# A change to a kernel

A Trainium2 kernel in raw Bass. Each change is traced through the code before it is run; then its result is given, and at the end why.

## The inputs

From the reference program:

~~~python
kernel_name = 'mk_decoder_postln_d2_seqx_r8_b56b14'
~~~

The reference program's inputs, by name, type and shape:

~~~text
x: float32 [4, 512, 128]
ctx_1024: float32 [4, 77, 128]
mask_BxSxS2_bf0: bool [4, 512, 77]
mask_Bx1xSxS2_ik1: int32 [4, 1, 512, 77]
L0_attn_in_proj_weight: float32 [384, 128]
L0_attn_in_proj_bias: float32 [384]
L0_attn_rel_pos_keys: float32 [33, 128]
L0_attn_out_w: float32 [128, 128]
L0_attn_out_b: float32 [128]
L0_xattn_Wq: float32 [128, 128]
L0_xattn_Wk: float32 [128, 128]
L0_xattn_Wv: float32 [128, 128]
L0_xattn_Wo: float32 [128, 128]
L0_ffn_ln_g: float32 [128]
L0_ffn_ln_b: float32 [128]
L0_ffn_bn_g: float32 [128]
L0_ffn_bn_b: float32 [128]
L0_ffn_bn_mean: float32 [128]
L0_ffn_bn_var: float32 [128]
L0_ffn_Wr: float32 [128, 8]
L0_ffn_br: float32 [8]
L0_ffn_W_down: float32 [8, 128, 64]
L0_ffn_b_down: float32 [8, 64]
L0_ffn_W_up: float32 [8, 64, 128]
L0_ffn_b_up: float32 [8, 128]
L1_attn_Wq: float32 [128, 128]
L1_attn_bq: float32 [128]
L1_attn_Wk: float32 [128, 128]
L1_attn_bk: float32 [128]
L1_attn_Wv: float32 [128, 128]
L1_attn_bv: float32 [128]
L1_attn_Wproj: float32 [16, 128]
L1_attn_log_bandwidth: float32 [16]
L1_xattn_WQ_w: float32 [128, 128]
L1_xattn_WQ_b: float32 [128]
L1_xattn_WK_w: float32 [128, 128]
L1_xattn_WK_b: float32 [128]
L1_xattn_WV_w: float32 [128, 128]
L1_xattn_WV_b: float32 [128]
L1_xattn_WO_w: float32 [128, 128]
L1_xattn_WO_b: float32 [128]
L1_ffn_ln1_w: float32 [2, 128]
L1_ffn_ln1_b: float32 [2, 128]
L1_ffn_ln2_w: float32 [2, 128]
L1_ffn_ln2_b: float32 [2, 128]
L1_ffn_wq: float32 [2, 128, 128]
L1_ffn_wk: float32 [2, 128, 128]
L1_ffn_wv: float32 [2, 128, 128]
L1_ffn_wo: float32 [2, 128, 128]
L1_ffn_bq: float32 [2, 128]
L1_ffn_bk: float32 [2, 128]
L1_ffn_bv: float32 [2, 128]
L1_ffn_bo: float32 [2, 128]
L1_ffn_gate_w: float32 [2, 128, 8]
L1_ffn_gate_b: float32 [2, 8]
L1_ffn_e_w1: float32 [2, 8, 128, 512]
L1_ffn_e_b1: float32 [2, 8, 512]
L1_ffn_e_w2: float32 [2, 8, 512, 128]
L1_ffn_e_b2: float32 [2, 8, 128]
~~~

## The kernel

This version passes the check below. Parts that the changes do not touch are left out, as marked.

~~~python
from contextlib import ExitStack
import numpy as np
import concourse.bass as bass
from concourse import mybir
F32 = mybir.dt.float32
BF16 = mybir.dt.bfloat16
I32 = mybir.dt.int32
U8 = mybir.dt.uint8
ALU = mybir.AluOpType
ACT = mybir.ActivationFunctionType
AX = mybir.AxisListType.X
B, S, D = 4, 512, 128
H, HD = 16, 8
T = S // 128
K2 = 77
E = 8
# ... lines 17 to 32 stand in the diff
     "x1_q", "x1_k", "x1_v", "x1_o", "s0_q", "s0_k", "s0_v", "s0_o", "s1_q", "s1_k", "s1_v", "s1_o"])}
C = {n: i for i, n in enumerate(
    ["a_q", "a_k", "ln_g", "ln_b", "bn_g", "bn_b", "bn_mean", "bn_var", "b_q", "b_k", "x1_q", "x1_k",
# ... lines 36 to 48 stand in the diff
    with ExitStack() as ctx:
        def sb(name, shape, dt=F32):
            return ctx.enter_context(nc.sbuf_tensor(f"sb_{name}", shape, dt))
        named = {}
        phase = ctx.enter_context(ExitStack())
        def sem(name):
            if name not in named:
                named[name] = phase.enter_context(nc.semaphore(name))
            return named[name]
        def after(p, name, count):
            return sem(f"{p[0]}_{name}"), count + (FIRST_LAYER[p[0]].get(name, 1) if p[1] == "1" else 0)
# ... lines 60 to 66 left out
        general = ctx.enter_context(nc.psum_tensor("general", [128, 2, 512], F32))
        scores = ctx.enter_context(nc.psum_tensor("scores", [128, 2, 1536], F32))
        def bank(i):
            return scores[:, i // 3, (i % 3) * 512:(i % 3) * 512 + 512]
        w = sb("w", [128, len(W), 128])
        cols = sb("cols", [128, len(C)])
        rows = sb("rows", [128, len(R), 128])
# ... lines 74 to 86 stand in the diff
        wdown = sb("wdown", [128, E, HH])
        bdown = sb("bdown", [HH, E])
# ... lines 89 to 93 left out
        half = sb("half", [128, T])
# ... lines 95 to 97 left out
        xb = sb("xb", [128, T, 128])
        r = sb("r", [128, T, 128])
        nrm = sb("nrm", [128, T, 128])
# ... lines 101 to 104 left out
        rstd = sb("rstd", [128, T])
# ... lines 106 to 143 stand in the diff
        zb = sb("zb", [128, 128])
        lg = sb("lg", [128, 10, T, E])
        lm = sb("lm", [128, 10, T])
        wds = sb("wds", [128, HH])
# ... lines 148 to 169 stand in the diff
        ckd = nc.dram_tensor("ck_scratch", (2, 3, 128, K2), BF16).ap()
# ... lines 171 to 179 left out
        def over_tiles(row):
            return row.unsqueeze(1).to_broadcast([128, T, 128])
        with nc.Block() as block:
            loads = [(w, A["w"]), (cols, A["cols"]), (gates, A["gates"]), (wproj, A["wproj"]),
                     (relcol, A["relcol"]), (ident, A["ident"]), (blk, A["blk"]), (tri, A["tri"]),
# ... lines 185 to 191 stand in the diff
                    sp.dma_start(dst[:], src).then_inc(sem("p_loaded"), 16)
                for dst, src, n in spread:
                    sp.dma_start(dst[:], src).then_inc(sem("p_loaded"), 16)
            n_loads = 16 * (len(loads) + len(spread))
# ... lines 196 to 211 stand in the diff
            def _(act):
                act.wait_ge(sem("p_negabs"), 1)
                nc.scalar.activation(bw[:, 2, :], bw[:, 1, :], ACT.Exp).then_inc(sem("p_exp"), 1)
                act.wait_ge(sem("p_exp"), 1)
                nc.scalar.activation(bw[:, 3, :], bw[:, 2, :], ACT.Ln, bias=1.0).then_inc(sem("p_ln"), 1)
# ... lines 217 to 250 left out
        def norm_pool(pool, chain, n):
            pool.wait_ge(sem("ln_stats"), n + 1)
            chain(nc.gpsimd.tensor_scalar(var[:], mv[:, :, 1], EPS, None, ALU.add))
            nc.gpsimd.tensor_tensor(rstd[:], var[:], half[:], ALU.pow).then_inc(sem("ln_rstd"), 1)
        def turn(dst, src):
# ... lines 256 to 261 stand in the diff
                                     start=True, stop=True)
# ... lines 263 to 265 left out
        def split(engine, chain, part, res, src):
            chain(engine.tensor_copy(part[0], src))
# ... lines 268 to 273 stand in the diff
            with nc.Block() as block:
# ... lines 275 to 393 left out
                    .then_inc(sem("cv"), 1)
        def context_scalar(act):
            act.wait_ge(sem("cx_turned"), 1)
            nc.scalar.activation(cxt[:], bank(0)[:, 0:K2], ACT.Copy).then_inc(sem("cxt"), 1)
            act.wait_ge(sem("ck"), 1)
            nc.scalar.activation(ck32[:, 0, :], bank(1)[:, 0:K2], ACT.Copy).then_inc(sem("ck32"), 1)
# ... lines 400 to 409 stand in the diff
                split(nc.gpsimd, chain, [ckpart[:, j, i, :] for i in range(3)], ckres[:, j, :], ck32[:, j, :])\
# ... lines 411 to 426 stand in the diff
        def stack_sync(sp, p, what, scratch, part, stack, which):
            sp.wait_ge(*after(p, f"{what}_split", 1))
            sp.dma_start(scratch.rearrange("i p n -> p i n"), part[:]).then_inc(sem(f"{p[0]}_{what}_parked"), 16)
            sp.wait_ge(*after(p, f"{what}_parked", 16))
            for c, pair in enumerate(PAIRS):
# ... lines 432 to 465 stand in the diff
            turn(general[:, 0, :], x).then_inc(sem(f"{p[0]}_turned"), 1)
            pe.wait_ge(*after(p, "ft", 1))
            nc.tensor.matmul(general[:, 1, :], weight(f"{p}_q"), ft[:], start=True, stop=True)\
# ... lines 469 to 476 stand in the diff
            for t in range(T):
                if t >= 2:
                    pe.wait_ge(*after(p, "maxed", t - 1))
                for g in range(3):
                    h0 = g * CROSS_PER_BANK
                    nh = min(CROSS_PER_BANK, H - h0)
                    at = g * 512
# ... lines 484 to 486 left out
                    for h in range(h0, h0 + nh):
                        i = nc.tensor.matmul(scores[:, t % 2, at:at + K2], qs[0:KP, h, t * 128:(t + 1) * 128],
# ... lines 489 to 522 stand in the diff
            act.wait_ge(*after(p, "turned", 1))
            nc.scalar.activation(ft[:], general[:, 0, :], ACT.Copy).then_inc(sem(f"{p[0]}_ft"), 1)
# ... lines 525 to 545 stand in the diff
                for g in range(3):
                    h0 = g * CROSS_PER_BANK
                    nh = min(CROSS_PER_BANK, H - h0)
# ... lines 549 to 551 left out
                i.then_inc(sem(f"{p[0]}_maxed"), 1)
            dve.wait_ge(*after(p, "maxed", T))
# ... lines 554 to 591 stand in the diff
            pe.wait_ge(sem("f_zb"), 1)
            nc.tensor.matmul(general[:, 1, 0:E], zb[:], gates[:, 0, :], start=True, stop=True)\
# ... lines 594 to 647 left out
        def bump_tensor(pe, n):
# ... lines 649 to 653 left out
            project_tokens(bank(1), ft, weight("b_v")).then_inc(sem("b_v"), 1)
# ... lines 655 to 659 left out
            pe.wait_ge(sem("b_vb"), 1)
            pe.wait_ge(sem("b_zk_ready"), 1)
            for h in range(H + 1):
                if h < H:
                    if h >= 2:
                        pe.wait_ge(sem("b_dist"), h - 1)
                    nc.tensor.matmul(bank(h % 2), selb[:, h, :], zpart[:], start=True, stop=True)\
                        .then_inc(sem("b_spread"), 1)
# ... lines 668 to 679 stand in the diff
            act.wait_ge(sem("b_k"), 1)
            nc.scalar.activation(k32[:], general[:, 1, :], ACT.Identity, bias=col("b_k")).then_inc(sem("b_k32"), 1)
            act.wait_ge(sem("b_q"), 1)
            nc.scalar.activation(q32[:], bank(0), ACT.Identity, bias=col("b_q")).then_inc(sem("b_q32"), 1)
            act.wait_ge(sem("b_zk_ready"), 1)
            for h in range(H):
                act.wait_ge(sem("b_spread"), h + 1)
                if h >= 2:
                    act.wait_ge(sem("b_hat"), h - 1)
# ... lines 689 to 705 stand in the diff
                                    ALU.mult).then_inc(sem("b_zk_ready"), 1)
            for h in range(H):
                dve.wait_ge(sem("b_dist"), h + 1)
                if h >= 2:
# ... lines 710 to 723 stand in the diff
            pe.wait_ge(sem("ln_done"), n)
            turn(general[:, 0, :], nrm).then_inc(sem(f"{p[0]}_turned"), 1)
            pe.wait_ge(*after(p, "ft", 1))
            nc.tensor.matmul(general[:, 1, :], weight(f"{p}_q"), ft[:], start=True, stop=True)\
                .then_inc(sem(f"{p[0]}_q"), 1)
            nc.tensor.matmul(bank(0), weight(f"{p}_k"), ft[:], start=True, stop=True).then_inc(sem(f"{p[0]}_k"), 1)
# ... lines 730 to 770 stand in the diff
            act.wait_ge(*after(p, "turned", 1))
            nc.scalar.activation(ft[:], general[:, 0, :], ACT.Identity, bias=col(f"{p}_b"), scale=col(f"{p}_g"))\
                .then_inc(sem(f"{p[0]}_ft"), 1)
            act.wait_ge(*after(p, "q", 1))
            nc.scalar.activation(q32[:], general[:, 1, :], ACT.Identity, bias=sc[:, 1 + l:2 + l], scale=SCALE)\
# ... lines 776 to 816 stand in the diff
        def moe_tensor(pe, l, n):
            p = f"m{l}"
            pe.wait_ge(sem("ln_done"), n)
            turn(general[:, 0, :], nrm).then_inc(sem(f"{p[0]}_turned"), 1)
# ... lines 821 to 920 left out
        def moe_pick_sync(sp):
            sp.wait_ge(sem("m1_pick"), 1)
            for j in range(2):
# ... lines 924 to 926 left out
                sp.dma_start(b1p[:, j, :], A["b1"][1, :, bass.ds(e, 1), :].rearrange("p a n -> p (a n)"))\
# ... lines 928 to 934 stand in the diff
                def _(sp):
# ... lines 936 to 938 left out
                    stack_sync(sp, "x1", "q", qd[1], qpart, qs, 0)
                    max_sync(sp, "x1")
# ... lines 941 to 947 stand in the diff
                        .then_inc(sem("stored"), 16)
# ... lines 949 to 970 left out
                    moe_scalar(act, 1)
# ... lines 972 to 978 stand in the diff
                    def with_bias(name, ready, p):
# ... lines 980 to 993 left out
                def _(dve):
# ... lines 995 to 1001 stand in the diff
# ... lines 1002 to 1011 left out
def lay_out(i):
    def t(a):
        return np.ascontiguousarray(np.transpose(a))
# ... lines 1015 to 1029 left out
    rows = [ipb[2 * D:], i["L0_attn_out_b"], i["L1_attn_bv"], i["L1_xattn_WV_b"], i["L1_xattn_WO_b"]]
# ... lines 1031 to 1038 left out
    for part in range(3):
        for h in range(H):
            sel[part * 32 + h, h] = 1
    def all_parts(a, n):
        return np.broadcast_to(np.concatenate(a).reshape(1, n), (128, n))
    m0 = i["mask_BxSxS2_bf0"]
    m1 = i["mask_Bx1xSxS2_ik1"][:, 0]
    out = {
        "x": i["x"], "ctx": i["ctx_1024"], "mask0": m0, "mask0t": np.transpose(m0, (0, 2, 1)),
        "mask1": m1, "mask1t": np.transpose(m1, (0, 2, 1)),
# ... lines 1049 to 1055 stand in the diff
        "rev": np.broadcast_to(np.arange(E, 0, -1).astype(np.float32), (128, E)),
# ... lines 1057 to 1075 left out
~~~

## The check

Each version is built for the chip and then run in the instruction-level simulator with its race detector on. The run must end, and the outputs must be finite and agree with the reference within bounds. A version can fail by a data race, a semaphore race, a deadlock, NaN or inf, wrong values, a read of memory that it has not written, or a refusal by the build. The simulator fills memory that was never written with NaN and refuses most reads of bytes that still belong to an earlier tile.

## Change 1, to the kernel above

~~~diff
--- before.py
+++ after.py
@@ -17,16 +17,17 @@
 DFF = 512
 NB = DFF // 128
 HH = 64
-V1 = HD + 1
 SCALE = float(HD) ** -0.5
 EPS = 1e-5
 BIG = 1e30
 REL = 16
 PAIRS = [(0, 0), (0, 1), (1, 0), (1, 1), (0, 2), (2, 0)]
 KP = HD * len(PAIRS)
-KM = KP + 3
-STRIP = [0, 512, 1024, 896]
-STRIPS = 1280
+MROW = 64
+KM = MROW + 3
+GROUP = 4
+VW = 2 * GROUP * HD
+G = H // GROUP
 CROSS_PER_BANK = 6
 W = {n: i for i, n in enumerate(
     ["a_q", "a_k", "a_v", "a_o", "x0_q", "x0_k", "x0_v", "x0_o", "b_q", "b_k", "b_v",
@@ -36,13 +37,19 @@
      "s0_g", "s0_b", "s0_q", "s0_k", "m0_g", "m0_b", "s1_g", "s1_b", "s1_q", "s1_k", "m1_g", "m1_b"])}
 R = {n: i for i, n in enumerate(
     ["a_v", "a_o", "b_v", "x1_v", "x1_o", "s0_v", "s0_o", "s1_v", "s1_o"])}
-JOBS = [(t, h, 4 // (t + 1) or 1) for t in range(T) for h in range(0, H, 4 // (t + 1) or 1)]
+MAX_BANKS = [(t, h, GROUP // (t + 1) or 1) for t in range(T) for h in range(0, GROUP, GROUP // (t + 1) or 1)]
+PAIR_BANKS = [[(0, 0, 0)], [(0, 1, 0), (0, 3, 384)], [(1, 0, 0)], [(1, 1, 0), (1, 3, 384)], [(0, 2, 0), (1, 2, 256)]]
+KEY_BANKS = [[(2 * pair + h, kb, at) for h, kb, at in b] for pair in range(H // 2) for b in PAIR_BANKS]
+PER_GROUP = len(KEY_BANKS) // G
+RING = 4
+SLOTS = 8
 STACKED = 16 * len(PAIRS)
 FIRST_LAYER = {
-    "x": {"xb": 0, "q_parked": 16, "q_stacked": STACKED, "tok_scores": T, "maxed": T, "mstacked": 48, "key_scores": H,
+    "x": {"att": G, "xb": 0, "q_parked": 16, "q_stacked": STACKED, "tok_scores": T, "maxed": T, "mstacked": 48, "key_scores": H,
           "probs": H, "pv": H},
-    "s": {"q_parked": 16, "q_stacked": STACKED, "k_parked": 16, "k_stacked": STACKED, "tok_scores": len(JOBS),
-          "maxed": len(JOBS), "mstacked": 48, "key_scores": H, "probs": H, "pv": H},
+    "s": {"att": G, "q_parked": 16, "q_stacked": STACKED, "k_parked": 16, "k_stacked": STACKED,
+          "tok_scores": G * len(MAX_BANKS), "maxed": G * len(MAX_BANKS), "mstacked": 48 * G, "mparts": G,
+          "mturned": G, "mrows": G, "key_scores": len(KEY_BANKS), "probs": len(KEY_BANKS), "pv": len(KEY_BANKS)},
     "m": {"up": E * NB, "hid": E * NB, "down": E + 1, "acc": E + 1},
 }
 def build(nc, A, out):
@@ -74,13 +81,12 @@
         gates = sb("gates", [128, 3, E])
         gate_rows = sb("gate_rows", [128, 3, E])
         wproj = sb("wproj", [128, H])
-        bw = sb("bw", [128, 6, H])
+        bw = sb("bw", [128, 6, H + 1])
         relcol = sb("relcol", [128, 7])
         ident = sb("ident", [128, 128])
         identb = sb("identb", [128, 128], BF16)
         blk = sb("blk", [128, H])
         rel = sb("rel", [128, 7, H])
-        tri = sb("tri", [128, 2, 128])
         trib = sb("trib", [128, 2, 128], BF16)
         selb = sb("selb", [96, H, 128], BF16)
         rev = sb("rev", [128, E])
@@ -106,38 +112,34 @@
         ft = sb("ft", [128, S])
         q32 = sb("q32", [128, S])
         k32 = sb("k32", [128, S])
-        qres = sb("qres", [128, S])
-        kres = sb("kres", [128, S])
         qpart = sb("qpart", [128, 3, S], BF16)
         kpart = sb("kpart", [128, 3, S], BF16)
-        qs = sb("qs", [64, H, S], BF16)
-        ks = sb("ks", [64, H, S], BF16)
-        v9 = sb("v9", [128, T, H, V1])
+        qs = sb("qs", [KM, H, S], BF16)
+        ks = sb("ks", [KM, H, S], BF16)
+        values = sb("values", [128, T, H, VW])
         rmax = sb("rmax", [128, T, H])
         negmax = sb("negmax", [128, T, H])
-        mres = sb("mres", [H, S])
-        mpart = sb("mpart", [H, 3, S], BF16)
-        recip = sb("recip", [128, T * H, 1])
+        mres = sb("mres", [128, T, H])
+        mparts = sb("mparts", [128, T, 3, H], BF16)
+        mrows = sb("mrows", [3 * H, 2, S], BF16)
+        recip = sb("recip", [128, S])
         att = sb("att", [128, T, 128])
         cx = sb("cx", [K2, 128])
         cxt = sb("cxt", [128, K2])
         ck32 = sb("ck32", [128, 2, K2])
         ckres = sb("ckres", [128, 2, K2])
         ckpart = sb("ckpart", [128, 2, 3, K2], BF16)
-        cks = sb("cks", [64, 2, H, K2], BF16)
-        cv9 = sb("cv9", [K2, 2, H, V1])
+        cks = sb("cks", [KM, 2, H, K2], BF16)
+        cvalues = sb("cvalues", [K2, 2, H, VW])
         mask0 = sb("mask0", [128, T, K2], U8)
         mask0t = sb("mask0t", [K2, S], U8)
         mask1 = sb("mask1", [128, T, K2], I32)
         mask1t = sb("mask1t", [K2, S], I32)
         cbias = sb("cbias", [128, 2, T, K2], BF16)
-        cbiast = sb("cbiast", [K2, 2, S], BF16)
+        cbiast = sb("cbiast", [K2, S], BF16)
         shut = sb("shut", [128, T, K2])
-        shutt = sb("shutt", [K2, S])
+        opent = sb("opent", [K2, S])
         anyshut = sb("anyshut", [128, T])
-        e0 = sb("e0", [128, T * H, 1])
-        full9 = sb("full9", [128, T * H, V1])
-        u9 = sb("u9", [128, T * H, V1])
         sm = sb("sm", [128, T, 4, H])
         smx = sb("smx", [128, T, H])
         zsum = sb("zsum", [128, 4])
@@ -148,22 +150,26 @@
         bds = sb("bds", [HH, 1])
         wus = sb("wus", [HH + 1, 128])
         hid = sb("hid", [HH + 1, S])
-        cwt = sb("cwt", [E, T, 128])
+        cwt = k32[0:E, :].rearrange("p (t n) -> p t n", t=T)
         pick = sb("pick", [128, 2], I32)
-        w1p = sb("w1p", [128, 2, DFF])
         b1p = sb("b1p", [128, 2, NB])
-        w2p = sb("w2p", [128, 2, NB, 128])
         zk = sb("zk", [128, T, H])
-        zres = mres
+        zres = sb("zres", [H, S])
+        zmid = sb("zmid", [H, S], BF16)
         zpart = sb("zpart", [96, S], BF16)
-        vb = sb("vb", [128, T, 128])
+        vb = nrm
         dist = sb("dist", [128, 2, T, S])
         hat = sb("hat", [128, 2, T, S])
         hb = dist
         prod = hat[:, 0]
         flat = hat[:].rearrange("p a t s -> p (a t s)")
-        probs = flat[:, 0:3 * STRIPS].rearrange("p (r n) -> p r n", r=3)
+        probs = flat.rearrange("p (r n) -> p r n", r=SLOTS)
+        w1p = flat[:, 0:2 * DFF].rearrange("p (e n) -> p e n", e=2)
+        w2p = flat[:, 2 * DFF:4 * DFF].rearrange("p (e c n) -> p e c n", e=2, c=NB)
+        qres = dist[:, 0, 0, :]
+        kres = dist[:, 0, 1, :]
         sel = flat[0:96, 0:H * 128].rearrange("p (h n) -> p h n", h=H)
+        tri = flat[:, H * 128:(H + 2) * 128].rearrange("p (a n) -> p a n", a=2)
         x1d = nc.dram_tensor("x1_scratch", (B, S, D), F32).ap()
         qd = nc.dram_tensor("q_scratch", (4, 3, 128, S), BF16).ap()
         kd = nc.dram_tensor("k_scratch", (2, 3, 128, S), BF16).ap()
@@ -185,7 +191,7 @@
                      (sel, A["sel"]), (wdown, A["wdown"]), (bdown, A["bdown"]), (wup, A["wup"]),
                      (b2, A["b2"]), (b1, A["b1"][0]), (w1, A["w1"][0]), (w2, A["w2"][0])]
             spread = [(rows, A["rows"], len(R) * 128), (gate_rows, A["gate_rows"], 3 * E),
-                      (bw[:, 0, :], A["bw"], H), (rev, A["rev"], E)]
+                      (bw[:, 0, :], A["bw"], H + 1), (rev, A["rev"], E)]
             @block.sync
             def _(sp):
                 for dst, src in loads:
@@ -196,16 +202,22 @@
             @block.gpsimd
             def _(pool):
                 chain = Chain(pool, "p_pool_chain")
-                nc.gpsimd.memset(half[:], -0.5)
-                nc.gpsimd.memset(ks[:], 1.0)
-                nc.gpsimd.memset(cks[:], 1.0)
-                nc.gpsimd.memset(qs[:], 0.0)
-                nc.gpsimd.memset(zpart[:], 0.0)
-                nc.gpsimd.memset(v9[:], 1.0)
-                nc.gpsimd.memset(cv9[:], 1.0)
+                chain(nc.gpsimd.memset(half[:], -0.5))
+                chain(nc.gpsimd.memset(ks[:], 0.0))
+                chain(nc.gpsimd.memset(cks[:], 0.0))
+                chain(nc.gpsimd.memset(qs[:], 0.0))
+                chain(nc.gpsimd.memset(zpart[:], 0.0))
+                chain(nc.gpsimd.memset(values[:], 0.0))
+                chain(nc.gpsimd.memset(cvalues[:], 0.0))
                 nc.gpsimd.memset(hid[:], 1.0).then_inc(sem("p_set"), 1)
                 pool.wait_ge(sem("p_loaded"), n_loads)
                 pool.wait_ge(sem("p_set"), 1)
+                chain(nc.gpsimd.memset(ks[MROW:KM, :, :], 1.0))
+                chain(nc.gpsimd.memset(cks[MROW:KM, :, :, :], 1.0))
+                for j in range(GROUP):
+                    one = slice(VW // 2 + j * HD, VW // 2 + (j + 1) * HD)
+                    chain(nc.gpsimd.memset(values[:, :, j::GROUP, one], 1.0))
+                    chain(nc.gpsimd.memset(cvalues[:, :, j::GROUP, one], 1.0))
                 chain(nc.gpsimd.tensor_scalar(bnr[:, 0:1], col("bn_var"), EPS, None, ALU.add))
                 chain(nc.gpsimd.tensor_tensor(bnr[:, 1:2], bnr[:, 0:1], half[:, 0:1], ALU.pow))
             @block.scalar
@@ -256,6 +268,10 @@
             for t in range(T):
                 i = nc.tensor.transpose(dst[:, t * 128:(t + 1) * 128], src[:, t, :], ident[:])
             return i
+        def turn_features(dst, src):
+            for t in range(T):
+                i = nc.tensor.transpose(dst[:, t * 128:(t + 1) * 128], src[:, t, :], ident[:])
+            return i
         def project_tokens(dst, feat, weight, n=128):
             for t in range(T):
                 i = nc.tensor.matmul(dst[:, t * n:(t + 1) * n], feat[:, t * 128:(t + 1) * 128], weight,
@@ -268,6 +284,19 @@
             chain(engine.tensor_tensor(res, src, part[0], ALU.subtract))
             chain(engine.tensor_copy(part[1], res))
             return engine.tensor_tensor(part[2], res, part[1], ALU.subtract)
+        def place_values(dst, src, bias, tiles):
+            for j in range(GROUP):
+                if tiles:
+                    o = dst[:, :, j::GROUP, j * HD:(j + 1) * HD]
+                    i_ = src.rearrange("p t (g j d) -> p t g j d", j=GROUP, d=HD)[:, :, :, j, :]
+                    b_ = bias.rearrange("p (g j d) -> p g j d", j=GROUP, d=HD)[:, :, j, :].unsqueeze(1)\
+                        .to_broadcast([128, T, G, HD])
+                else:
+                    o = dst[:, j::GROUP, j * HD:(j + 1) * HD]
+                    i_ = src.rearrange("p (g j d) -> p g j d", j=GROUP, d=HD)[:, :, j, :]
+                    b_ = bias and bias[0].rearrange("p (g j d) -> p g j d", j=GROUP, d=HD)[:, :, j, :]
+                i = nc.vector.tensor_copy(o, i_) if b_ is None else nc.vector.tensor_tensor(o, i_, b_, ALU.add)
+            return i
         def tok(bank_ap):
             return bank_ap.rearrange("p (t n) -> p t n", t=T)
         with nc.Fori(0, T) as chunk:
@@ -400,10 +429,6 @@
             act.wait_ge(sem("ck"), 2)
             nc.scalar.activation(ck32[:, 1, :], bank(2)[:, 0:K2], ACT.Identity, bias=col("x1_k"))\
                 .then_inc(sem("ck32"), 1)
-            act.wait_ge(sem("cv"), 1)
-            nc.scalar.activation(cv9[:, 0, :, 0:HD],
-                                 bank(3)[0:K2, 0:128].rearrange("p (h d) -> p h d", d=HD), ACT.Copy)\
-                .then_inc(sem("cv9"), 1)
         def context_pool(pool, chain):
             for j in range(2):
                 pool.wait_ge(sem("ck32"), j + 1)
@@ -411,16 +436,15 @@
                     .then_inc(sem("ck_split"), 1)
             pool.wait_ge(sem("masks_loaded"), 64)
             nc.gpsimd.tensor_scalar(cbias[:, 0, :, :], mask0[:], -BIG, None, ALU.mult)
-            nc.gpsimd.tensor_scalar(cbiast[:, 0, :], mask0t[:], -BIG, None, ALU.mult)
+            nc.gpsimd.tensor_scalar(cbiast[:], mask0t[:], -BIG, None, ALU.mult)
             nc.gpsimd.tensor_scalar(cbias[:, 1, :, :], mask1[:], 0.0, -BIG, ALU.is_equal, ALU.mult)
-            nc.gpsimd.tensor_scalar(cbiast[:, 1, :], mask1t[:], 0.0, -BIG, ALU.is_equal, ALU.mult)
-            nc.gpsimd.tensor_scalar(shutt[:], mask1t[:], 0.0, None, ALU.is_equal)
+            nc.gpsimd.tensor_scalar(opent[:], mask1t[:], 0.0, 0.5, ALU.is_equal, ALU.is_lt)
             nc.gpsimd.tensor_scalar(shut[:], mask1[:], 0.0, None, ALU.is_equal).then_inc(sem("masks_ready"), 1)
         def context_vector(dve, chain):
             dve.wait_ge(sem("cv"), 2)
-            nc.vector.tensor_tensor(cv9[:, 1, :, 0:HD], bank(4)[0:K2, 0:128].rearrange("p (h d) -> p h d", d=HD),
-                                    rows[0:K2, R["x1_v"], :].rearrange("p (h d) -> p h d", d=HD), ALU.add)\
-                .then_inc(sem("cv9_1"), 1)
+            place_values(cvalues[:, 0], bank(3)[0:K2, 0:128], None, False)
+            place_values(cvalues[:, 1], bank(4)[0:K2, 0:128], [rows[0:K2, R["x1_v"], :]], False)\
+                .then_inc(sem("cvalues"), 1)
             dve.wait_ge(sem("masks_ready"), 1)
             chain(nc.vector.tensor_reduce(anyshut[:], shut[:], AX, ALU.max))
             chain(nc.vector.tensor_scalar(anyshut[:], anyshut[:], -1.0, BIG, ALU.add, ALU.mult))
@@ -432,34 +456,43 @@
                 sp.dma_start(stack[c * HD:(c + 1) * HD, :, :],
                              scratch[pair[which]].rearrange("(h d) n -> d h n", d=HD))\
                     .then_inc(sem(f"{p[0]}_{what}_stacked"), 16)
-        def max_sync(sp, p):
-            sp.wait_ge(*after(p, "mpart", 1))
+        def max_sync(sp, p, g=0, heads=H):
+            sp.wait_ge(*after(p, "mrows", g + 1))
             for i in range(3):
-                sp.dma_start(qs[KP + i:KP + i + 1, :, :], mpart[:, i, :]).then_inc(sem(f"{p[0]}_mstacked"), 16)
-        def max_turn_tensor(pe, p):
-            pe.wait_ge(*after(p, "negmax", 1))
+                sp.dma_start(qs[MROW + i:MROW + i + 1, g * heads:(g + 1) * heads, :],
+                             mrows[i * heads:(i + 1) * heads, g % 2, :]).then_inc(sem(f"{p[0]}_mstacked"), 16)
+        def max_split_vector(dve, chain, p, g=0, heads=H):
+            a = slice(g * heads, (g + 1) * heads)
+            part = mparts[:].rearrange("p t i h -> p t (i h)")[:, :, 0:3 * heads]\
+                .rearrange("p t (i h) -> p t i h", i=3)
+            chain(nc.vector.tensor_copy(part[:, :, 0, :], negmax[:, :, a]))
+            chain(nc.vector.tensor_tensor(mres[:, :, a], negmax[:, :, a], part[:, :, 0, :], ALU.subtract))
+            chain(nc.vector.tensor_copy(part[:, :, 1, :], mres[:, :, a]))
+            nc.vector.tensor_tensor(part[:, :, 2, :], mres[:, :, a], part[:, :, 1, :], ALU.subtract)\
+                .then_inc(sem(f"{p[0]}_mparts"), 1)
+        def max_turn_tensor(pe, p, dst, g=0, heads=H):
+            pe.wait_ge(*after(p, "mparts", g + 1))
             for t in range(T):
-                i = nc.tensor.transpose(general[0:H, 0, t * 128:(t + 1) * 128], negmax[:, t, :], ident[:])
-            i.then_inc(sem(f"{p[0]}_max_turned"), 1)
-            pe.wait_ge(*after(p, "mstacked", 48))
-        def max_split_vector(dve, chain, p):
-            dve.wait_ge(*after(p, "max_turned", 1))
-            m = general[0:H, 0, :]
-            chain(nc.vector.tensor_copy(mpart[:, 0, :], m))
-            chain(nc.vector.tensor_tensor(mres[:], m, mpart[:, 0, :], ALU.subtract))
-            chain(nc.vector.tensor_copy(mpart[:, 1, :], mres[:]))
-            nc.vector.tensor_tensor(mpart[:, 2, :], mres[:], mpart[:, 1, :], ALU.subtract)\
-                .then_inc(sem(f"{p[0]}_mpart"), 1)
-        def out9(j):
-            return general[:, j, 0:2 * H * V1].rearrange("p (a c) -> p a c", c=V1)
+                i = nc.tensor.matmul(dst[0:3 * heads, t * 128:(t + 1) * 128],
+                                     mparts[:].rearrange("p t i h -> p t (i h)")[:, t, 0:3 * heads], identb[:],
+                                     start=True, stop=True)
+            i.then_inc(sem(f"{p[0]}_mturned"), 1)
+        def max_rows_vector(dve, p, src, g=0, heads=H):
+            dve.wait_ge(*after(p, "mturned", g + 1))
+            if g >= 2:
+                dve.wait_ge(*after(p, "mstacked", 48 * (g - 1)))
+            nc.vector.tensor_copy(mrows[0:3 * heads, g % 2, :], src[0:3 * heads, :]).then_inc(sem(f"{p[0]}_mrows"), 1)
+        def out_rows(g):
+            at = (g % 2) * VW
+            return general[at:at + VW // 2, g // 2, :], general[at + VW // 2:at + VW, g // 2, :]
+        def attention_out(chain, p, g):
+            val, total = out_rows(g)
+            to = slice(g * VW // 2, (g + 1) * VW // 2)
+            chain(nc.vector.reciprocal(recip[to, :], total))
+            nc.vector.tensor_tensor(ft[to, :], val, recip[to, :], ALU.mult).then_inc(sem(f"{p[0]}_att"), 1)
         def finish_tensor(pe, p, wo):
-            pe.wait_ge(*after(p, "att", 1))
-            turn(bank(0), att).then_inc(sem(f"{p[0]}_att_turned"), 1)
-            pe.wait_ge(*after(p, "att_ft", 1))
+            pe.wait_ge(*after(p, "att", G))
             project_tokens(bank(1), ft, weight(wo)).then_inc(sem(f"{p[0]}_y"), 1)
-        def finish_scalar(act, p):
-            act.wait_ge(*after(p, "att_turned", 1))
-            nc.scalar.activation(ft[:], bank(0), ACT.Copy).then_inc(sem(f"{p[0]}_att_ft"), 1)
         def cross_tensor(pe, j, ready, count):
             p = f"x{j}"
             pe.wait_ge(sem(ready), count)
@@ -469,8 +502,7 @@
                 .then_inc(sem(f"{p[0]}_q"), 1)
             pe.wait_ge(sem("masks_ready"), 1)
             if j == 0:
-                pe.wait_ge(sem("cv9"), 1)
-                pe.wait_ge(sem("cv9_1"), 1)
+                pe.wait_ge(sem("cvalues"), 1)
                 pe.wait_ge(sem("ck32"), 2)
             pe.wait_ge(sem(f"ck_stacked{j}"), STACKED)
             pe.wait_ge(*after(p, "q_stacked", STACKED))
@@ -489,34 +521,33 @@
                                              cks[0:KP, j, h, :], start=False, stop=(h == h0 + nh - 1))
                         at += K2
                 i.then_inc(sem(f"{p[0]}_tok_scores"), 1)
-            if j == 1:
-                pe.wait_ge(*after(p, "maxed", T - 1))
-                for t in range(T):
-                    at = (t // 2) * 512 + (t % 2) * H * V1
-                    i = nc.tensor.matmul(scores[:, 0, at:at + H * V1], shutt[:, t * 128:(t + 1) * 128],
-                                         cv9[:, 1, :, :].rearrange("p h c -> p (h c)"), start=True, stop=True)
-                i.then_inc(sem("x1_shut_sums"), 1)
-                pe.wait_ge(sem("x1_u9"), 1)
-            max_turn_tensor(pe, p)
-            for h in range(H + 1):
+            max_turn_tensor(pe, p, general[:, 0, :])
+            pe.wait_ge(*after(p, "mstacked", 48))
+            pe.wait_ge(*after(p, "maxed", T))
+            for h in range(H + 3):
                 if h < H:
                     if h >= 6:
                         pe.wait_ge(*after(p, "probs", h - 5))
-                    if h < 6:
-                        pe.wait_ge(*after(p, "maxed", T))
                     o = bank(h % 6)[0:K2, :]
-                    nc.tensor.matmul(o, identb[0:K2, 0:K2], cbiast[:, j, :], start=True, stop=False)
-                    nc.tensor.matmul(o, cks[0:KM, j, h, :], qs[0:KM, h, :], start=False, stop=True)\
-                        .then_inc(sem(f"{p[0]}_key_scores"), 1)
-                if h >= 1:
-                    g = h - 1
+                    if j == 0:
+                        nc.tensor.matmul(o, identb[0:K2, 0:K2], cbiast[:], start=True, stop=False)
+                        nc.tensor.matmul(o, cks[0:KM, j, h, :], qs[0:KM, h, :], start=False, stop=True)\
+                            .then_inc(sem("x_key_scores"), 1)
+                    else:
+                        nc.tensor.matmul(o, cks[0:KP, j, h, :], qs[0:KP, h, :], start=True, stop=False,
+                                         skip_group_check=True).then_inc(sem("x1_raw"), 1)
+                if j == 1 and 1 <= h <= H:
+                    pe.wait_ge(sem("x1_masked"), h)
+                    nc.tensor.matmul(bank((h - 1) % 6)[0:K2, :], cks[MROW:KM, j, h - 1, :], qs[MROW:KM, h - 1, :],
+                                     start=False, stop=True, skip_group_check=True)\
+                        .then_inc(sem("x_key_scores"), 1)
+                if h >= 3:
+                    g = h - 3
                     pe.wait_ge(*after(p, "probs", g + 1))
-                    for t in range(T):
-                        at = (t % 2) * H * V1 + g * V1
-                        i = nc.tensor.matmul(general[:, t // 2, at:at + V1],
-                                             probs[0:K2, g % 3, t * 128:(t + 1) * 128], cv9[:, j, g, :],
-                                             start=True, stop=True)
-                    i.then_inc(sem(f"{p[0]}_pv"), 1)
+                    at = (g // GROUP % 2) * VW
+                    nc.tensor.matmul(general[at:at + VW, g // GROUP // 2, :], cvalues[:, j, g, :],
+                                     probs[0:K2, g % SLOTS, :], start=(g % GROUP == 0), stop=(g % GROUP == GROUP - 1))\
+                        .then_inc(sem("x_pv"), 1)
             finish_tensor(pe, p, f"{p}_o")
         def cross_scalar(act, j):
             p = f"x{j}"
@@ -525,21 +556,16 @@
             act.wait_ge(*after(p, "q", 1))
             nc.scalar.activation(q32[:], general[:, 1, :], ACT.Identity, bias=(sc[:, 0:1] if j else 0.0), scale=SCALE)\
                 .then_inc(sem(f"{p[0]}_q32"), 1)
-            if j == 1:
-                act.wait_ge(*after(p, "negmax", 1))
-                nc.scalar.activation(e0[:, :, 0], negmax[:].rearrange("p t h -> p (t h)"), ACT.Exp,
-                                     bias=small[:, 0:1]).then_inc(sem("x1_e0"), 1)
             for h in range(H):
                 act.wait_ge(*after(p, "key_scores", h + 1))
-                if h >= 3:
-                    act.wait_ge(*after(p, "pv", h - 2))
-                nc.scalar.activation(probs[0:K2, h % 3, 0:S], bank(h % 6)[0:K2, :], ACT.Exp)\
-                    .then_inc(sem(f"{p[0]}_probs"), 1)
-            finish_scalar(act, p)
+                if h >= SLOTS:
+                    act.wait_ge(*after(p, "pv", h - SLOTS + 1))
+                nc.scalar.activation(probs[0:K2, h % SLOTS, :], bank(h % 6)[0:K2, :], ACT.Exp)\
+                    .then_inc(sem("x_probs"), 1)
         def cross_vector(dve, chain, j, n):
             p = f"x{j}"
             dve.wait_ge(*after(p, "q32", 1))
-            split(nc.vector, chain, [qpart[:, i, :] for i in range(3)], qres[:], q32[:])\
+            split(nc.vector, chain, [qpart[:, i, :] for i in range(3)], qres, q32[:])\
                 .then_inc(sem(f"{p[0]}_q_split"), 1)
             for t in range(T):
                 dve.wait_ge(*after(p, "tok_scores", t + 1))
@@ -554,38 +580,25 @@
             if j == 1:
                 chain(nc.vector.tensor_tensor(rmax[:], rmax[:], anyshut[:].unsqueeze(2).to_broadcast([128, T, H]),
                                               ALU.max))
-            nc.vector.tensor_scalar(negmax[:], rmax[:], -BIG / 10, -1.0, ALU.max, ALU.mult)\
-                .then_inc(sem(f"{p[0]}_negmax"), 1)
+            chain(nc.vector.tensor_scalar(negmax[:], rmax[:], -BIG / 10, -1.0, ALU.max, ALU.mult))
+            max_split_vector(dve, chain, p)
+            max_rows_vector(dve, p, general[:, 0, :])
+            def out_ready(g):
+                dve.wait_ge(*after(p, "pv", GROUP * (g + 1)))
+                attention_out(chain, p, g)
             if j == 1:
-                dve.wait_ge(sem("x1_shut_sums"), 1)
-                dve.wait_ge(sem("x1_e0"), 1)
-                for c in range(2):
-                    i = nc.vector.tensor_tensor(
-                        u9[:, c * 2 * H:(c + 1) * 2 * H, :],
-                        scores[:, 0, c * 512:c * 512 + 2 * H * V1].rearrange("p (a c) -> p a c", c=V1),
-                        e0[:, c * 2 * H:(c + 1) * 2 * H, :].to_broadcast([128, 2 * H, V1]), ALU.mult)
-                i.then_inc(sem("x1_u9"), 1)
-                dve.wait_ge(sem("x1_u9"), 1)
-            max_split_vector(dve, chain, p)
-            dve.wait_ge(*after(p, "pv", H))
-            attention_out(dve, chain, p, shut_too=(j == 1))
+                for h in range(H):
+                    dve.wait_ge(sem("x1_raw"), h + 1)
+                    o = bank(h % 6)[0:K2, :]
+                    nc.vector.scalar_tensor_tensor(out=o, in0=o, scalar=-1e-9, in1=opent[:], op0=ALU.add,
+                                                   op1=ALU.mult).then_inc(sem("x1_masked"), 1)
+            for g in range(G):
+                out_ready(g)
             dve.wait_ge(*after(p, "y", 1))
             if j == 1:
                 dve.wait_ge(*after(p, "xb", 1))
             chain(nc.vector.tensor_tensor(r[:], tok(bank(1)), (xb if j else x)[:], ALU.add))
             norm_vector(dve, chain, n, r, x)
-        def attention_out(dve, chain, p, shut_too=False):
-            for c in range(2):
-                a = slice(c * 2 * H, (c + 1) * 2 * H)
-                src = out9(c)
-                if shut_too:
-                    chain(nc.vector.tensor_tensor(full9[:, a, :], src, u9[:, a, :], ALU.add))
-                    src = full9[:, a, :]
-                chain(nc.vector.reciprocal(recip[:, a, :], src[:, :, HD:V1]))
-                i = nc.vector.tensor_tensor(
-                    att[:, 2 * c:2 * c + 2, :].rearrange("p t (h d) -> p (t h) d", d=HD), src[:, :, 0:HD],
-                    recip[:, a, :].to_broadcast([128, 2 * H, HD]), ALU.mult)
-            i.then_inc(sem(f"{p[0]}_att"), 1)
         def ffn0_tensor(pe, n):
             pe.wait_ge(sem("ln_done"), n)
             turn(general[:, 0, :], nrm).then_inc(sem("f_turned"), 1)
@@ -668,12 +681,14 @@
                 if h >= 1:
                     g = h - 1
                     pe.wait_ge(sem("b_hat"), g + 1)
-                    for t in range(T):
-                        for kb in range(T):
-                            i = nc.tensor.matmul(general[:, 0, (t * H + g) * HD:(t * H + g + 1) * HD],
-                                                 hat[:, g % 2, kb, t * 128:(t + 1) * 128],
-                                                 vb[:, kb, g * HD:(g + 1) * HD], start=(kb == 0), stop=(kb == T - 1))
+                    at = (g // GROUP) * VW // 2
+                    for kb in range(T):
+                        i = nc.tensor.matmul(general[at:at + VW // 2, 0, :], values[:, kb, g, 0:VW // 2],
+                                             hat[:, g % 2, kb, :], start=(kb == 0 and g % GROUP == 0),
+                                             stop=(kb == T - 1 and g % GROUP == GROUP - 1))
                     i.then_inc(sem("b_sum"), 1)
+            pe.wait_ge(sem("b_scaled"), 1)
+            turn_features(bank(2), att).then_inc(sem("b_y"), 1)
         def bump_scalar(act):
             act.wait_ge(sem("b_turned"), 1)
             nc.scalar.activation(ft[:], general[:, 0, :], ACT.Copy).then_inc(sem("b_ft"), 1)
@@ -689,17 +704,19 @@
                 for kb in range(T):
                     i = nc.scalar.activation(dist[:, h % 2, kb, :], bank(h % 2), ACT.Abs, bias=zk[:, kb, h:h + 1])
                 i.then_inc(sem("b_dist"), 1)
+            act.wait_ge(sem("b_sum"), H)
+            nc.scalar.activation(att[:].rearrange("p t n -> p (t n)"), general[:, 0, :], ACT.Copy,
+                                 scale=bw[:, 5, H:H + 1]).then_inc(sem("b_scaled"), 1)
         def bump_vector(dve, chain, n):
             dve.wait_ge(sem("b_v"), 1)
-            nc.vector.tensor_tensor(vb[:], tok(bank(1)), over_tiles(rows[:, R["b_v"], :]), ALU.add)\
-                .then_inc(sem("b_vb"), 1)
+            place_values(values, tok(bank(1)), rows[:, R["b_v"], :], True).then_inc(sem("b_vb"), 1)
             dve.wait_ge(sem("b_zq"), 1)
             m = bank(2)[0:H, :]
             chain(nc.vector.tensor_copy(zpart[0:H, :], m))
             chain(nc.vector.tensor_tensor(zres[:], m, zpart[0:H, :], ALU.subtract))
-            chain(nc.vector.tensor_copy(mpart[:, 0, :], zres[:]))
+            chain(nc.vector.tensor_copy(zmid[:], zres[:]))
             nc.vector.tensor_copy(zpart[32:32 + H, :], zres[:])
-            nc.vector.tensor_tensor(zpart[64:64 + H, :], zres[:], mpart[:, 0, :], ALU.subtract)\
+            nc.vector.tensor_tensor(zpart[64:64 + H, :], zres[:], zmid[:], ALU.subtract)\
                 .then_inc(sem("b_zpart"), 1)
             dve.wait_ge(sem("b_zk"), 1)
             nc.vector.tensor_scalar(zk[:], bank(3)[:, 0:T * H].rearrange("p (t h) -> p t h", t=T), -1.0, None,
@@ -710,14 +727,8 @@
                     dve.wait_ge(sem("b_sum"), h - 1)
                 nc.vector.tensor_scalar(hat[:, h % 2, :, :], dist[:, h % 2, :, :], bw[:, 1, h:h + 1],
                                         bw[:, 1, h:h + 1], ALU.min, ALU.subtract).then_inc(sem("b_hat"), 1)
-            dve.wait_ge(sem("b_sum"), H)
-            for t in range(T):
-                i = nc.vector.tensor_tensor(
-                    r[:, t, :].rearrange("p (h d) -> p h d", d=HD),
-                    general[:, 0, t * 128:(t + 1) * 128].rearrange("p (h d) -> p h d", d=HD),
-                    bw[:, 5, :].unsqueeze(2).to_broadcast([128, H, HD]), ALU.mult)
-            chain(i)
-            chain(nc.vector.tensor_tensor(r[:], r[:], x[:], ALU.add))
+            dve.wait_ge(sem("b_y"), 1)
+            chain(nc.vector.tensor_tensor(r[:], tok(bank(2)), x[:], ALU.add))
             norm_vector(dve, chain, n, r, x)
         def self_tensor(pe, l, n):
             p = f"s{l}"
@@ -730,41 +741,63 @@
             project_tokens(bank(1), ft, weight(f"{p}_v")).then_inc(sem(f"{p[0]}_v"), 1)
             pe.wait_ge(*after(p, "q_stacked", STACKED))
             pe.wait_ge(*after(p, "k_stacked", STACKED))
-            pe.wait_ge(*after(p, "v9", 1))
-            for i, (t, h0, nh) in enumerate(JOBS):
-                if i >= 6:
-                    pe.wait_ge(*after(p, "maxed", i - 5))
+            pe.wait_ge(*after(p, "values", 1))
+            def max_bank(g, k):
+                t, h0, nh = MAX_BANKS[k]
+                n = g * len(MAX_BANKS) + k
+                if n >= 2:
+                    pe.wait_ge(*after(p, "maxed", n - 1))
+                if k < 2 and g >= 1:
+                    pe.wait_ge(*after(p, "mrows", g))
                 kl = (t + 1) * 128
+                o = bank(4 + n % 2)
                 for h in range(h0, h0 + nh):
                     at = (h - h0) * kl
-                    nc.tensor.matmul(bank(i % 6)[:, at:at + kl], qs[0:KP, h, t * 128:kl], ks[0:KP, h, 0:kl],
-                                     start=True, stop=False)
-                    last = nc.tensor.matmul(bank(i % 6)[:, at + t * 128:at + kl], identb[:], trib[:, 0, :],
+                    nc.tensor.matmul(o[:, at:at + kl], qs[0:KP, g * GROUP + h, t * 128:kl],
+                                     ks[0:KP, g * GROUP + h, 0:kl], start=True, stop=False)
+                    last = nc.tensor.matmul(o[:, at + t * 128:at + kl], identb[:], trib[:, 0, :],
                                             start=False, stop=True)
-                last.then_inc(sem(f"{p[0]}_tok_scores"), 1)
-            max_turn_tensor(pe, p)
-            pe.wait_ge(*after(p, "maxed", len(JOBS)))
-            for h in range(H + 1):
-                if h < H:
-                    if h >= 2:
-                        pe.wait_ge(*after(p, "probs", h - 1))
-                    for kb in range(T):
-                        at, nq = STRIP[kb], S - kb * 128
-                        nc.tensor.matmul(scores[:, h % 2, at:at + nq], ks[0:KM, h, kb * 128:(kb + 1) * 128],
-                                         qs[0:KM, h, kb * 128:S], start=True, stop=False)
-                        last = nc.tensor.matmul(scores[:, h % 2, at:at + 128], identb[:], trib[:, 1, :],
-                                                start=False, stop=True)
-                    last.then_inc(sem(f"{p[0]}_key_scores"), 1)
-                if h >= 1:
-                    g = h - 1
-                    pe.wait_ge(*after(p, "probs", g + 1))
-                    for t in range(T):
-                        o = (t % 2) * H * V1 + g * V1
-                        for kb in range(t + 1):
-                            at = STRIP[kb] + (t - kb) * 128
-                            last = nc.tensor.matmul(general[:, t // 2, o:o + V1], probs[:, g % 3, at:at + 128],
-                                                    v9[:, kb, g, :], start=(kb == 0), stop=(kb == t))
-                    last.then_inc(sem(f"{p[0]}_pv"), 1)
+                last.then_inc(sem("s_tok_scores"), 1)
+            def turn_bank(g):
+                n = (g + 1) * len(MAX_BANKS)
+                pe.wait_ge(*after(p, "maxed", n - 1))
+                max_turn_tensor(pe, p, bank(4 + n % 2), g, GROUP)
+            def key_bank(u):
+                if u >= RING:
+                    pe.wait_ge(*after(p, "probs", u - RING + 1))
+                if u % PER_GROUP == 0:
+                    pe.wait_ge(*after(p, "mstacked", 48 * (u // PER_GROUP + 1)))
+                o = bank(u % RING)
+                for h, kb, at in KEY_BANKS[u]:
+                    nc.tensor.matmul(o[:, at:at + S - kb * 128], ks[0:KM, h, kb * 128:(kb + 1) * 128],
+                                     qs[0:KM, h, kb * 128:S], start=True, stop=False)
+                    last = nc.tensor.matmul(o[:, at:at + 128], identb[:], trib[:, 1, :], start=False, stop=True)
+                last.then_inc(sem("s_key_scores"), 1)
+            def value_bank(u):
+                pe.wait_ge(*after(p, "probs", u + 1))
+                for h, kb, at in KEY_BANKS[u]:
+                    row = (h // GROUP % 2) * VW
+                    last = nc.tensor.matmul(general[row:row + VW, h // GROUP // 2, kb * 128:S], values[:, kb, h, :],
+                                            probs[:, u % SLOTS, at:at + S - kb * 128],
+                                            start=(u % PER_GROUP == 0),
+                                            stop=(u % PER_GROUP == PER_GROUP - 1 and h % 2 == 1))
+                last.then_inc(sem("s_pv"), 1)
+            for g in range(2):
+                for k in range(len(MAX_BANKS)):
+                    max_bank(g, k)
+                turn_bank(g)
+            for u in range(len(KEY_BANKS) + 2):
+                if u < len(KEY_BANKS):
+                    key_bank(u)
+                g, k = u // PER_GROUP + 2, u % PER_GROUP
+                if g < G:
+                    max_bank(g, k)
+                    if k == PER_GROUP - 1:
+                        for k in range(PER_GROUP, len(MAX_BANKS)):
+                            max_bank(g, k)
+                        turn_bank(g)
+                if u >= 2:
+                    value_bank(u - 2)
             finish_tensor(pe, p, f"{p}_o")
         def self_scalar(act, l):
             p = f"s{l}"
@@ -776,41 +809,47 @@
                 .then_inc(sem(f"{p[0]}_q32"), 1)
             act.wait_ge(*after(p, "k", 1))
             nc.scalar.activation(k32[:], bank(0), ACT.Identity, bias=col(f"{p}_k")).then_inc(sem(f"{p[0]}_k32"), 1)
-            for h in range(H):
-                act.wait_ge(*after(p, "key_scores", h + 1))
-                if h >= 3:
-                    act.wait_ge(*after(p, "pv", h - 2))
-                nc.scalar.activation(probs[:, h % 3, :], scores[:, h % 2, 0:STRIPS], ACT.Exp)\
-                    .then_inc(sem(f"{p[0]}_probs"), 1)
-            finish_scalar(act, p)
+            for u in range(len(KEY_BANKS)):
+                act.wait_ge(*after(p, "key_scores", u + 1))
+                if u >= SLOTS:
+                    act.wait_ge(*after(p, "pv", u - SLOTS + 1))
+                nc.scalar.activation(probs[:, u % SLOTS, :], bank(u % RING), ACT.Exp).then_inc(sem("s_probs"), 1)
         def self_pool(pool, chain, l):
             p = f"s{l}"
             pool.wait_ge(*after(p, "k32", 1))
-            split(nc.gpsimd, chain, [kpart[:, i, :] for i in range(3)], kres[:], k32[:])\
+            split(nc.gpsimd, chain, [kpart[:, i, :] for i in range(3)], kres, k32[:])\
                 .then_inc(sem(f"{p[0]}_k_split"), 1)
         def self_vector(dve, chain, l, n):
             p = f"s{l}"
             norm_vector(dve, chain, n, x, nrm)
             dve.wait_ge(*after(p, "q32", 1))
-            split(nc.vector, chain, [qpart[:, i, :] for i in range(3)], qres[:], q32[:])\
+            split(nc.vector, chain, [qpart[:, i, :] for i in range(3)], qres, q32[:])\
                 .then_inc(sem(f"{p[0]}_q_split"), 1)
             dve.wait_ge(*after(p, "v", 1))
-            for t in range(T):
-                i = nc.vector.tensor_tensor(
-                    v9[:, t, :, 0:HD], bank(1)[:, t * 128:(t + 1) * 128].rearrange("p (h d) -> p h d", d=HD),
-                    rows[:, R[f"{p}_v"], :].rearrange("p (h d) -> p h d", d=HD), ALU.add)
-            i.then_inc(sem(f"{p[0]}_v9"), 1)
-            for i, (t, h0, nh) in enumerate(JOBS):
-                dve.wait_ge(*after(p, "tok_scores", i + 1))
-                kl = (t + 1) * 128
-                nc.vector.tensor_reduce(rmax[:, t, h0:h0 + nh],
-                                        bank(i % 6)[:, 0:nh * kl].rearrange("p (h k) -> p h k", k=kl), AX, ALU.max)\
-                    .then_inc(sem(f"{p[0]}_maxed"), 1)
-            dve.wait_ge(*after(p, "maxed", len(JOBS)))
-            nc.vector.tensor_scalar(negmax[:], rmax[:], -1.0, None, ALU.mult).then_inc(sem(f"{p[0]}_negmax"), 1)
-            max_split_vector(dve, chain, p)
-            dve.wait_ge(*after(p, "pv", H))
-            attention_out(dve, chain, p)
+            place_values(values, tok(bank(1)), rows[:, R[f"{p}_v"], :], True).then_inc(sem("s_values"), 1)
+            def maxima(g):
+                for k, (t, h0, nh) in enumerate(MAX_BANKS):
+                    n = g * len(MAX_BANKS) + k
+                    dve.wait_ge(*after(p, "tok_scores", n + 1))
+                    kl = (t + 1) * 128
+                    nc.vector.tensor_reduce(rmax[:, t, g * GROUP + h0:g * GROUP + h0 + nh],
+                                            bank(4 + n % 2)[:, 0:nh * kl].rearrange("p (h k) -> p h k", k=kl),
+                                            AX, ALU.max).then_inc(sem("s_maxed"), 1)
+                dve.wait_ge(*after(p, "maxed", (g + 1) * len(MAX_BANKS)))
+                a = slice(g * GROUP, (g + 1) * GROUP)
+                chain(nc.vector.tensor_scalar(negmax[:, :, a], rmax[:, :, a], -1.0, None, ALU.mult))
+                max_split_vector(dve, chain, p, g, GROUP)
+                max_rows_vector(dve, p, bank(4 + (g + 1) * len(MAX_BANKS) % 2), g, GROUP)
+            def outputs(g):
+                dve.wait_ge(*after(p, "pv", PER_GROUP * (g + 1)))
+                attention_out(chain, p, g)
+            maxima(0)
+            maxima(1)
+            maxima(2)
+            outputs(0)
+            maxima(3)
+            for g in range(1, G):
+                outputs(g)
             dve.wait_ge(*after(p, "y", 1))
             dve.wait_ge(*after(p, "xb", 1))
             chain(nc.vector.tensor_tensor(x[:], tok(bank(1)), xb[:], ALU.add))
@@ -928,7 +967,6 @@
                     .then_inc(sem("m1_picked"), 16)
                 sp.dma_start(w2p[:, j, :, :], A["w2"][1, :, bass.ds(e, 1), :, :].rearrange("p a c n -> p (a c) n"))\
                     .then_inc(sem("m1_picked"), 16)
-        small = sb("small", [128, 1])
         with nc.Fori(0, B) as b:
             with nc.Block() as block:
                 @block.sync
@@ -941,7 +979,8 @@
                     for l in range(2):
                         stack_sync(sp, f"s{l}", "q", qd[2 + l], qpart, qs, 0)
                         stack_sync(sp, f"s{l}", "k", kd[l], kpart, ks, 1)
-                        max_sync(sp, f"s{l}")
+                        for g in range(G):
+                            max_sync(sp, f"s{l}", g, GROUP)
                     moe_pick_sync(sp)
                     sp.wait_ge(sem("ln_done"), 10)
                     sp.dma_start(out[bass.ds(b, 1), :, :].rearrange("a (t p) n -> p (a t) n", p=128), nrm[:])\
@@ -972,7 +1011,6 @@
                 @block.gpsimd
                 def _(pool):
                     chain = Chain(pool, "pool_chain")
-                    nc.gpsimd.memset(small[:], 1e-9).then_inc(sem("small"), 1)
                     context_pool(pool, chain)
                     for n in range(4):
                         norm_pool(pool, chain, n)
@@ -995,7 +1033,6 @@
                     chain = Chain(dve, "dve_chain")
                     context_vector(dve, chain)
                     dve.wait_ge(sem("x_loaded"), 16)
-                    dve.wait_ge(sem("small"), 1)
                     cross_vector(dve, chain, 0, 0)
                     ffn0_vector(dve, chain, 1)
                     bump_vector(dve, chain, 3)
@@ -1049,7 +1086,8 @@
         "w": np.stack(w, 1), "cols": np.stack(cols, 1),
         "rows": all_parts(rows, len(R) * 128).reshape(128, len(R), 128),
         "gates": np.stack(gates, 1), "gate_rows": all_parts(gate_rows, 3 * E).reshape(128, 3, E),
-        "wproj": t(i["L1_attn_Wproj"]), "bw": all_parts([i["L1_attn_log_bandwidth"]], H),
+        "wproj": t(i["L1_attn_Wproj"]), "bw": np.concatenate([all_parts([i["L1_attn_log_bandwidth"]], H),
+                              np.repeat(i["L1_attn_log_bandwidth"], HD)[:, None]], 1),
         "relcol": np.tile(t(near), (H, 1)), "ident": np.eye(128, dtype=np.float32),
         "blk": np.repeat(np.eye(H, dtype=np.float32), HD, axis=0),
         "tri": np.stack([t(late), late], 1), "sel": sel,
~~~

### Trace

1. The diff in order.
   - Constants: `MROW = 64`, `KM = 67`, `VW = 64`, `G = 4`, `MAX_BANKS`, `KEY_BANKS`, `RING = 4`, `SLOTS = 8`, and new `FIRST_LAYER` counts.
   - Buffers: `values`, `cvalues`, `mparts`, `mrows`, `zres` and `zmid` are new. `probs`, `w1p`, `w2p`, `sel` and `tri` view `hat`; `qres` and `kres` view `dist`; `cwt` views `k32`; `vb` is `nrm`.
   - Prologue: pool memsets; `bw` gains a column.
   - Helpers: `turn_features`, `place_values`, the row-max helpers, and `out_rows`/`attention_out` on `general` and `ft`.
   - Cross: PV is transposed, and layer 1 masks on VectorE through `x1_raw` and `x1_masked`.
   - Bump: sums in feature layout, then `b_scaled` and `b_y`.
   - Self: per-group maxima in banks 4 and 5, keys in banks 0 to 3, `max_sync` once per group.
   - The `small` buffer and its semaphore go; the host `bw` is extended.

2. Tables. `MAX_BANKS` has 1 + 2 + 4 + 4 = 11 entries per group. `PAIR_BANKS` has 5, so `KEY_BANKS` has 8 * 5 = 40 and `PER_GROUP` is 10. Widths are 512, 384 + 128, 512, 384 + 128 and 256 + 256, so every exp reads a fully written bank. `FIRST_LAYER` gives 44 maxima, 40 key scores and 192 for `mstacked`, which match.

3. Space. The additions are values 16384, cvalues 8192, recip 1792, mrows 2048, zres and zmid 3072, mparts 384: 31872 bytes. The removals are w1p/w2p 8192, qres/kres 4096, full9/u9/v9 6912, cv9 1152, cwt and vb 4096, tri 1024, half of cbiast 1024, mpart 3072, e0 256, mres 1792: 31616. Growth is about 256 bytes.

4. Are rows 48 to 63 of the stacks clean? `memset(ks[:], 0.0)`, the same for `cks`, and `qs` zeroed cover them. Rows 64 to 66 of `ks` and `cks` become 1.0 after the `p_set` wait. They multiply the three max parts. The operands start at partition 64. This closes.

5. `values`: head j of a group fills columns 8j to 8j+7, and ones fill 32+8j onward. Output rows 0 to 31 are then values and rows 32 to 63 sums. For g=3, `at` is 64 in bank 1; `val` is 64:96, `total` 96:128, `to` 96:128. The `ft` row is 32g+8j+d, which is feature 8h+d. In `attention_out`, one input is in PSUM and one in SBUF, so the two-SBUF-input quadrant hazard does not arise.

6. PSUM flags. In `value_bank`, u=0 starts over columns 0:512, and all later matmuls of the group accumulate. Group 1 starts on rows 64:128 of the same bank; the Trainium skill's PSUM page says a start clears bits only in written quadrants, so group 0 is kept. VectorE reading rows 0:64 while TensorE writes 64:128 uses different quadrants. In cross layer 1, the raw matmul sets the bits, VectorE rewrites the data without changing bits, and the `start=False` max matmul adds. Both orders are held by `x1_raw` and `x1_masked`.

7. Banks 4 and 5 in self. Group 0 uses n=0..10; the turn uses n=11, bank 5, after `maxed` 10, which covers n=9. Group 1's k=0 is n=11, the same bank, and waits `mrows` 1, hence VectorE's copy. For u=10, `max_bank(3,0)` is n=33 and waits `maxed` 32, all in group 2. At u=11 n=34 waits 33, also met, then `value_bank(9)` raises `s_pv` to 10 and `outputs(0)` proceeds. No cycle appears.

8. Probability slots: u=8 waits `pv` 1. Key ring: u=4 waits `probs` 1. The last, u=39, waits `pv` 32 and `probs` 36. These close. In bump, `bank(2)` is rewritten only after `b_scaled`, which follows all sums and so the earlier reading of `zq` into `zpart`.

9. The per-group max DMAs. SP runs `for g in range(G): max_sync(...)`. Each waits `mrows` g+1 and issues three DMAs, each adding 16 to the one semaphore `s_mstacked`. Can group 1's DMAs be in flight while group 0's are? Group 0's three are issued at `mrows` 1. SP then waits only for `mrows` 2 and has no wait on `mstacked`.

10. What gates `mrows` 2? On VectorE, `maxima(1)` waits `tok_scores`, `maxed` and `mturned` 2. In `max_rows_vector` the `mstacked` wait stands under `if g >= 2`, so g=1 skips it. TensorE runs both groups' max banks and turns in `for g in range(2)` before `key_bank(0)`, whose `mstacked` wait is its first. Nothing holds group 1's DMAs until group 0's have landed.

11. The waits. `key_bank(0)` needs `mstacked` 48, and the group's ten key banks then read `qs` rows 64 to 66 for heads 0 to 3. `maxima(2)` also needs 48 and then overwrites `mrows[:, 0, :]`, the source of group 0's DMAs. With six DMAs possibly outstanding, up to 96 can arrive in any mix, so 48 may comprise increments of group 1 with a group 0 DMA unfinished. The Trainium skill's DMA page says completion is not FIFO per issuing engine and that two in-flight DMAs sharing one semaphore can satisfy a wait before the earlier one has landed.

12. Does the old code's count close this? There, one batch of three DMAs was awaited at its full 48, so no later increment could stand in. The q and k stack waits still take the full 96. Cross keeps one batch of 48. Only the self loop has partial waits. Groups 2 and 3 have the same shape: `mrows` 3 needs 48, not 96, so group 2 may be issued while group 1 is open, and the waits for 96 and 144 are ambiguous as well.

13. Weighing. Layout, flags, banks and progress hold on the printed lines. The fault is the shared `s_mstacked`: a wait for 48 that different increments can meet, in the first self layer. The order is missing on every schedule, whatever the timing shows. The stale read and the overwrite of `mrows` are its consequences, and the ambiguous wait comes before either. A semaphore race is the forecast.

Verdict before the run: it fails with a semaphore race (chance of passing: 14 in 100).

### Result

The version failed with a semaphore race.

~~~text
SemaphoreRace: SP (I-495) increments semaphore 150:s_mstacked from 48 to 64 and is not ordered after PE (I-1232)'s wait for it >= 48, which can be met by SP (I-491) (incremented it to 16), SP (I-492) (incremented it to 32), SP (I-493) (incremented it to 48) and also by SP (I-492) (incremented it to 32), SP (I-493) (incremented it to 48) and this update: on hardware the wait may pass after either.
~~~

## Trying a fix

Steps 9 to 12 found this: SP I-491 to I-493 are group 0's DMAs, I-495 is one of group 1's, and PE I-1232 waits for 48. SP must wait for each group's full count before issuing the next; in `max_sync` that covers every partial wait.

~~~diff
--- before.py
+++ after.py
@@ -458,4 +458,6 @@
                     .then_inc(sem(f"{p[0]}_{what}_stacked"), 16)
         def max_sync(sp, p, g=0, heads=H):
+            if g >= 1:
+                sp.wait_ge(*after(p, "mstacked", 48 * g))
             sp.wait_ge(*after(p, "mrows", g + 1))
             for i in range(3):
~~~

Group g's increments now follow all 48 * g counted ones, so waits for 48, 96 and 144 each have one meaning. The first-layer total of 192 stays right, and layer 1's group 0 already follows TensorE's wait for 192. SP waits there only on DMAs already issued, so no cycle arises. No semaphore or buffer is added. The remaining risk is a second fault hidden in the large rewrite, in shared buffers or left-out lines. Chance of passing: 77 in 100.

The patched version passed the check.

The pass confirms that SP's wait in `max_sync` removes the reported ambiguity with the counts unchanged; the patched version was not run on a chip. It cures the fault and gives up one overlap: group g+1's DMAs can no longer be in flight with group g's. That layer 1's group 0 follows TensorE's wait for 192 shows on the printed lines: SP waits for layer 1's first `mrows`, which VectorE raises after a wait for `mturned`, and TensorE raises that one after its layer 0 work.

## Why change 1 failed

An increment that a wait did not count is safe when it is ordered after the wait or after the increments that the wait counted; here it was ordered after neither. The old kernel was protected because it sent one batch of three per layer and waited for all 48.

The result on a chip could be wrong too. The Trainium skill's DMA page reports stale data on trn2 when DMAs in flight share a semaphore. By its rule, a copy with slowest dim 4 probably uses 4 engines and posts 12 at once, so six could give 72 before data lands (not run). `qs` rows 64 to 66 could be stale, or `mrows` overwritten early.

The trace in hindsight. The forecast was right, by the real cause. Steps 9 to 11 decided it. Step 7 is false in "waits `maxed` 32, all in group 2": the 32 maxima are n=0 to 31, eleven in group 0, eleven in group 1 and ten in group 2. Its conclusion of no cycle stands. The other counts recompute: 11, 40, 10, 192, 31872 and 31616. The result settles the doubt about 48. The ambiguity at 96 and 144 and the early overwrite of `mrows` in steps 11 and 12 are not named by the message; in the patched version SP issues a group's DMAs only after all earlier groups' have landed, which closes both.

To carry over. When one batch of DMAs becomes several batches on one semaphore, check for each partial wait whether the next batch can be issued before the earlier one has landed in full. While the batches can be in flight together, a cumulative count such as 48 of 192 does not tell whose increments arrived.
